# Re-paced weight staging: five chunks per steady iteration across the sync, scalar and GpSimd queues, with a matching tail

A Trainium2 kernel in raw Bass, reviewed for correctness before it was run.

## The reference

~~~python
import numpy as np
import jax
import jax.numpy as jnp
def _softmax(x, axis=-1):
    return jax.nn.softmax(x, axis=axis)
def _gelu(x):
    return jax.nn.gelu(x, approximate=True)
def _silu(x):
    return jax.nn.silu(x)
def _sigmoid(x):
    return jax.nn.sigmoid(x)
def _layernorm(x, axis=-1, eps=1e-05):
    m = jnp.mean(x, axis=axis, keepdims=True)
    v = jnp.var(x, axis=axis, keepdims=True)
    return (x - m) / jnp.sqrt(v + eps)
def _scatter_add(tgt, idx, src, axis=0):
    return tgt.at[idx].add(src)
def _segment_sum(src, seg, n):
    return jax.ops.segment_sum(src, seg, n)
kernel_name = 'mk_seq_preln_d1_jaxref_r4_f75eec'
def setup_inputs(seed: int=0):
    np.random.seed(seed)
    _w = jnp.asarray
    def _L0_attn_setup():
        import jax, jax.numpy as jnp
        import numpy as np
        D_IN = 256
        D_OUT = 256
        key = jax.random.key(seed)
        kx, kq, kk, kv = jax.random.split(key, 4)
        x = jax.random.normal(kx, (4, 512, D_IN), dtype=jnp.float32)
        s = 1.0 / np.sqrt(D_IN)
        Wq = jax.random.uniform(kq, (D_IN, D_OUT), jnp.float32, -s, s)
        Wk = jax.random.uniform(kk, (D_IN, D_OUT), jnp.float32, -s, s)
        Wv = jax.random.uniform(kv, (D_IN, D_OUT), jnp.float32, -s, s)
        return {'x': x, 'Wq': Wq, 'Wk': Wk, 'Wv': Wv}
    _L0_attn_in = _L0_attn_setup()
    def _L0_ffn_setup():
        import jax, jax.numpy as jnp
        import numpy as np
        B, S, H = (2, 512, 256)
        E_ROUTED = 8
        TOP_K = 2
        I = 512
        key = jax.random.key(seed)
        ks = jax.random.split(key, 9)
        s = 0.02
        return {'x': jax.random.normal(ks[0], (B, S, H), dtype=jnp.float32), 'shared_gate': jax.random.normal(ks[1], (I, H), dtype=jnp.float32) * s, 'shared_up': jax.random.normal(ks[2], (I, H), dtype=jnp.float32) * s, 'shared_down': jax.random.normal(ks[3], (H, I), dtype=jnp.float32) * s, 'gate_w': jax.random.normal(ks[4], (E_ROUTED, H, I), dtype=jnp.float32) * s, 'up_w': jax.random.normal(ks[5], (E_ROUTED, H, I), dtype=jnp.float32) * s, 'down_w': jax.random.normal(ks[6], (E_ROUTED, I, H), dtype=jnp.float32) * s, 'router_w': jax.random.normal(ks[7], (E_ROUTED, H), dtype=jnp.float32) * s, 'routing_bias': jnp.zeros((E_ROUTED,), dtype=jnp.float32)}
    _L0_ffn_in = _L0_ffn_setup()
    _d = {'L0_attn_x': _L0_attn_in['x'], 'L0_attn_Wq': _L0_attn_in['Wq'], 'L0_attn_Wk': _L0_attn_in['Wk'], 'L0_attn_Wv': _L0_attn_in['Wv'], 'L0_ffn_shared_gate': _L0_ffn_in['shared_gate'], 'L0_ffn_shared_up': _L0_ffn_in['shared_up'], 'L0_ffn_shared_down': _L0_ffn_in['shared_down'], 'L0_ffn_gate_w': _L0_ffn_in['gate_w'], 'L0_ffn_up_w': _L0_ffn_in['up_w'], 'L0_ffn_down_w': _L0_ffn_in['down_w'], 'L0_ffn_router_w': _L0_ffn_in['router_w'], 'L0_ffn_routing_bias': _L0_ffn_in['routing_bias']}
    _x0 = _d['L0_attn_x']
    _d['L0_attn_x'] = jax.random.normal(jax.random.fold_in(jax.random.key(seed), 1), (8, 512, 256), dtype=_x0.dtype)
    del _x0
    return _d
def reference(L0_attn_x, L0_attn_Wq, L0_attn_Wk, L0_attn_Wv, L0_ffn_shared_gate, L0_ffn_shared_up, L0_ffn_shared_down, L0_ffn_gate_w, L0_ffn_up_w, L0_ffn_down_w, L0_ffn_router_w, L0_ffn_routing_bias):
    def _L0_attn_ref(x, Wq, Wk, Wv):
        import jax, jax.numpy as jnp
        import numpy as np
        D_IN = 256
        D_OUT = 256
        n = x.shape[1]
        q = jnp.einsum('bnd,de->bne', x, Wq)
        k = jnp.einsum('bnd,de->bne', x, Wk)
        v = jnp.einsum('bnd,de->bne', x, Wv)
        scores = jnp.einsum('bqe,bke->bqk', q, k)
        causal = jnp.tril(jnp.ones((n, n), dtype=bool))
        scores = jnp.where(causal, scores, -jnp.inf)
        attn = jax.nn.softmax(scores / jnp.sqrt(jnp.float32(k.shape[-1])), axis=-1)
        return jnp.einsum('bqk,bke->bqe', attn, v)
    def _L0_ffn_ref(x, shared_gate, shared_up, shared_down, gate_w, up_w, down_w, router_w, routing_bias):
        import jax, jax.numpy as jnp
        import numpy as np
        B, S, H = (2, 512, 256)
        E_ROUTED = 8
        TOP_K = 2
        I = 512
        b, s, h = x.shape
        shared = jnp.einsum('bsi,hi->bsh', jax.nn.silu(jnp.einsum('bsh,ih->bsi', x, shared_gate)) * jnp.einsum('bsh,ih->bsi', x, shared_up), shared_down)
        logits = jnp.einsum('bsh,eh->bse', x, router_w) + routing_bias
        probs = jax.nn.sigmoid(logits)
        scores, indices = jax.lax.top_k(probs, TOP_K)
        scores = scores / jnp.sum(scores, axis=-1, keepdims=True)
        t = b * s
        xf = x.reshape(t, h)
        idx = indices.reshape(t, TOP_K)
        sc = scores.reshape(t, TOP_K)
        w = jnp.zeros((t, E_ROUTED), dtype=x.dtype)
        w = w.at[jnp.arange(t)[:, None], idx].add(sc)
        g = jax.nn.silu(jnp.einsum('th,ehi->tei', xf, gate_w))
        u = jnp.einsum('th,ehi->tei', xf, up_w)
        combined = jnp.einsum('tei,eih,te->th', g * u, down_w, w)
        return shared + combined.reshape(b, s, h)
    x = L0_attn_x
    x = x + _L0_attn_ref(_layernorm(x, axis=-1), L0_attn_Wq, L0_attn_Wk, L0_attn_Wv)
    x = x + _L0_ffn_ref(_layernorm(x, axis=-1), L0_ffn_shared_gate, L0_ffn_shared_up, L0_ffn_shared_down, L0_ffn_gate_w, L0_ffn_up_w, L0_ffn_down_w, L0_ffn_router_w, L0_ffn_routing_bias)
    return x
_drawn_inputs = setup_inputs
def setup_inputs(seed=0):
    import zlib
    import numpy as np
    out = dict(_drawn_inputs(seed))
    spreads = {'L0_ffn_routing_bias': (0.0, 0.8)}
    factors = {'L0_ffn_gate_w': 3.398,
     'L0_ffn_up_w': 3.355,
     'L0_ffn_down_w': 3.355,
     'L0_ffn_router_w': 3.923,
     'L0_ffn_shared_gate': 2.858,
     'L0_ffn_shared_up': 2.692,
     'L0_ffn_shared_down': 2.703}
    for name, (base, spread) in spreads.items():
        noise = np.random.default_rng([zlib.crc32(name.encode()), seed]).standard_normal(out[name].shape)
        drawn = base * np.exp(spread * noise) if base else spread * noise
        out[name] = jnp.asarray(drawn.astype(out[name].dtype))
    for name, factor in factors.items():
        out[name] = (out[name] * factor).astype(out[name].dtype)
    return out
~~~

## The kernel before

This version passed the check below.

Parts that the change does not touch are left out, as marked.

~~~python
from contextlib import ExitStack
import concourse.bass as bass
from concourse import mybir
F32 = mybir.dt.float32
F16 = mybir.dt.float16
U8 = mybir.dt.uint8
BF16 = mybir.dt.bfloat16
I32 = mybir.dt.int32
ALU = mybir.AluOpType
ACT = mybir.ActivationFunctionType
X = mybir.AxisListType.X
ds = bass.ds
P = 128
B, S, D = 8, 512, 256
T = B * S
E, TOPK, I = 8, 2, 512
NB = S // P
KD = D // P
KI = I // P
NP = NB * (NB + 1) // 2
TT = 256
HP = P // 2
UNITS = (TOPK * T - E) // HP + E
PAIRS = (TOPK * T // HP - 3 * E) // 4
HALVES = E - 1
QUADS = (TOPK * T // HP - 7 * E) // 8
MORE = PAIRS - 2 * QUADS
EARLY = 2 * (QUADS - 1)
SINGLES = (UNITS - 4 * PAIRS - HALVES) // 2
TAB = PAIRS + SINGLES + HALVES
EPS = 1e-5
WS = 16.0
NEG = -1e30
FAR = float(1 << 20)
MAT = KD * I
WJ = 3 * MAT
CH = WJ // 4
CHUNKS = 4
REG = T + P
SPARE = E * REG
ROWS = (E + 1) * REG
RW = 2 * D + 2 * (1 + E)
RC = RW // 2
SHARED = T // TT
GROUPS = PAIRS // 2
FILL = 3
FIRST_ADDS = (("pair", 0), ("single", 0), ("single", 1), ("pair", 1), ("single", 2), ("single", 3), ("single", 4),
              ("pair", 2))
FIRST_SINGLES, FIRST_HALF = 6, 2
# ... lines 50 to 59 left out
ALL_ADDS, ADDED = added()
# ... lines 61 to 89 left out
def build(nc, x, wq_t, wk_t, wv, w_all, router, bias, out):
    with ExitStack() as ctx:
        ctx.enter_context(nc.allow_low_precision(reason="sums of whole numbers below 2^24, written as int32"))
        def sb(name, width, dt):
            return ctx.enter_context(nc.sbuf_tensor(name, [P, width], dt))
        def sem(name):
            return ctx.enter_context(nc.semaphore(name))
        rows = nc.dram_tensor("rows", [ROWS, RC], I32, kind="Internal").ap()
# ... lines 98 to 182 left out
        bank = [ctx.enter_context(nc.psum_tensor(f"bank{i}", [P, 512], F32)) for i in range(8)]
        G, U, Y = [bank[0], bank[2]], [bank[1], bank[3]], bank[4]
        PT0, PT1, PT2 = bank[5], bank[6], bank[7]
        GS, US, YS = bank[6], bank[7], bank[5]
        T_BANK, V_BANK, S_BANK, PV_BANK = (PT0, PT1), (U[0], U[1]), (G[1], PT0, PT1, PT2), (G[0], PT2)
# ... lines 188 to 235 left out
        dn_mm = sem("dn_mm")
        y_read, y_first = sem("y_read"), sem("y_first")
        xt_in = [sem("xt_in0"), sem("xt_in1")]
        xs_in = [sem("xs_in0"), sem("xs_in1")]
        ax_in = [sem(f"ax_in{i}") for i in range(4)]
        as_in = [sem(f"as_in{i}") for i in range(4)]
        gs_mm, ds_mm = sem("gs_mm"), sem("ds_mm")
        fs_tanh, fs_sg, fs_h, fs_hi, fs_lo = (sem(f"fs_{n}") for n in ("tanh", "sg", "h", "hi", "lo"))
        hs_in = sem("hs_in")
        ys_read = sem("ys_read")
        xh_in = [sem("xh_in0"), sem("xh_in1")]
        ah_in = [sem("ah_in0"), sem("ah_in1")]
        gh_mm, dh_mm, yh_read = sem("gh_mm"), sem("dh_mm"), sem("yh_read")
        fh_tanh, fh_sg, fh_h, fh_hi, fh_lo = (sem(f"fh_{n}") for n in ("tanh", "sg", "h", "hi", "lo"))
        y_out = sem("y_out")
        out_done = sem("out_done")
        sp_past, pool_past, dve_past, act_past = (sem(f"{n}_past") for n in ("sp", "pool", "dve", "act"))
        R_STEPS = 13
        LN_STEPS = 6
        T_STEPS, T2_STEPS, T3_STEPS = 20, 28, 26
        ROWS_PER = TOPK * NB * 16
        R_MASK = 7
        AW = 2 * (1 + E)
        def at(q):
            return q * (q + 1) // 2
        def p_parts(q):
            if q == 1:
                return phl1, 0
            return phl, (0, None, 2 * P, 8 * P)[q]
        def p_part(q, lo):
            t, o = p_parts(q)
            n = (q + 1) * P
            return t[:, o + lo * n:o + (lo + 1) * n]
        def scattered(b):
            return ROWS_PER * (b // 2 + 1)
        def xn2t_of(b):
            return xnt if b == B - 1 else (xn2t, xn2t_odd)[b % 2]
        def xnt_of(b):
            return xn2t_odd if b == 1 else xnt
        XN_BANK = (PT1, PT2)
        xnt4 = xnt[:, :].rearrange("p (n c r) -> p n c r", n=NB, r=P)
        def bank3(o):
            return o[:, :].rearrange("p (n r) -> p n r", r=P)
        def h_of_tile(t):
            return h_odd if isinstance(t, int) and t < SHARED and t % 2 else h
        def prefix_bank(r):
            return (Y, NB * E) if r == 0 else (PT1, 0) if r == B - 1 else (G[1], 0)
        def sidx_of(r):
            return stats[:, 0:TOPK * NB].bitcast(I32) if r == B - 1 else sidx[:, :]
        last_ident = xnrow[:, 0:2 * P].bitcast(F32)
        def y_part(ring, a):
            c = (ring % 2 * 2 + a) * D
            return ysb[ring // 2][:, c:c + D]
        PARTS = (Y, GS)
        LAST_CHUNKS = ((G[1], U[1]), (US, YS))
        def blk(t3):
            return t3.rearrange("p (n d) -> p n d", n=NB)
        def w_ap(j, part, off, n):
            at_ = part * WJ + off
            if isinstance(j, int):
                return w[:, j * (2 * WJ) + at_:j * (2 * WJ) + at_ + n]
            return w[:, :].bitcast(U8)[:, ds(j * (4 * WJ) + 2 * at_, 2 * n)].bitcast(F16)
        PASSES = ((0, 0), (0, 1), (1, 0))
        block = ctx.enter_context(nc.Block())
        @block.sync
        def _(sp):
            def x_load(b):
                if b < B:
                    sp.dma_start(blk(x1[:, b * NB * D:(b + 1) * NB * D]),
                                 x[b * S:(b + 1) * S, :].rearrange("(n p) d -> p n d", p=P)).then_inc(x_in[b], 16)
            def w_load(g):
                if g >= (E + 1) * CHUNKS:
                    return
                wait(sp, w_lo, g - 1)
                sp.dma_start(wst[:, (g % 2) * CH:(g % 2 + 1) * CH],
                             w_all[:, g * CH:(g + 1) * CH]).then_inc(w_in[g % 2], 16)
            def xn_transpose(b):
                if b >= B:
                    return
                if b != 1:
                    wait(sp, s_mm, NB * (1 if b == 2 else b))
                sp.wait_ge(xn_lo, b)
                sp.dma_start_transpose(xnt_of(b)[:, :].rearrange("p (n r) -> p n r", r=P),
                                       xnrow[:, :]).then_inc(xnt_in, 16)
            def xn2_transpose(b, h2):
                if b < 0:
                    return
                dst = xn2t_of(b)
                if h2 == 0:
                    wait(sp, gu_mm, 4 * b - 4)
                sp.wait_ge(xn2_lo, 2 * b + h2 + 1)
                for n in (2 * h2, 2 * h2 + 1):
                    sp.dma_start_transpose(
                        dst[:, n * 4 * P:(n + 1) * 4 * P].rearrange("p (c r) -> p c r", r=P),
                        xrow[b % 2][:, n * RW:n * RW + 2 * D]).then_inc(xn2t_in[b % 2], 16)
            def p_transpose(b, q):
                wait(sp, pv_mm, 2 * b)
                sp.wait_ge(p_lo, NB * b + q + 1)
                t, o = p_parts(q)
                sp.dma_start_transpose(
                    ptr[:, 2 * P * at(q):2 * P * at(q + 1)].rearrange("p (n r) -> p n r", r=P),
                    t[:, o:o + 2 * P * (q + 1)]).then_inc(pt_in[q], 16)
            def out_base(b):
                if b < 0:
                    return
                sp.wait_ge(y_read, 2 * b + 2)
                sp.dma_start(out[ds(b * S, S), :].rearrange("(n p) d -> p n d", p=P),
                             blk(x1[:, ds(b * (NB * D), NB * D)])).then_inc(out_done, 16)
            x_load(0)
            sp.dma_start(v[:, 0:1024].bitcast(F32).rearrange("p (k d) -> p k d", k=KD),
                         wq_t.rearrange("(k p) d -> p k d", p=P)).then_inc(qk_in, 16)
            sp.dma_start(v[:, 1024:2048].bitcast(F32).rearrange("p (k d) -> p k d", k=KD),
                         wk_t.rearrange("(k p) d -> p k d", p=P)).then_inc(qk_in, 16)
            sp.dma_start(tt[:, 0:1024].bitcast(F32).rearrange("p (k d) -> p k d", k=KD),
                         wv.rearrange("(k p) d -> p k d", p=P)).then_inc(wv_in, 16)
            sp.dma_start(tt[:, 1024:1024 + 2 * KD * E].bitcast(F32).rearrange("p (k d) -> p k d", k=KD),
                         router.rearrange("(k p) d -> p k d", p=P)).then_inc(small_in, 16)
            sp.dma_start(biases[:, 0:E], bias.partition_broadcast(P)).then_inc(small_in, 16)
            x_load(1)
            w_load(0)
            x_load(2)
            x_load(3)
            w_load(1)
            sp.wait_ge(c_dve, 2)
            sp.dma_start(out[T:T + P, :], p32[:, 0:D]).then_inc(dump_in, 16)
            xn_transpose(1)
            w_load(2)
            w_load(3)
            p_transpose(0, 0)
            x_load(4)
            p_transpose(0, 1)
            p_transpose(0, 2)
            p_transpose(0, 3)
            xn_transpose(2)
            w_load(4)
            w_load(5)
            p_transpose(1, 0)
            p_transpose(1, 1)
            p_transpose(1, 2)
            w_load(6)
            p_transpose(1, 3)
            x_load(5)
            w_load(7)
            xn2_transpose(0, 0)
            xn2_transpose(0, 1)
            w_load(8)
            xn_transpose(3)
            p_transpose(2, 0)
            w_load(9)
            xn2_transpose(1, 0)
            p_transpose(2, 1)
            w_load(10)
            xn2_transpose(1, 1)
            p_transpose(2, 2)
            p_transpose(2, 3)
            w_load(11)
            w_load(12)
            def iteration(i):
                out_base(i - 3)
                w_load(4 * i + 1)
                xn2_transpose(i - 1, 0)
                w_load(4 * i + 2)
                xn2_transpose(i - 1, 1)
                p_transpose(i, 0)
                xn_transpose(i + 1)
                p_transpose(i, 1)
                p_transpose(i, 2)
                p_transpose(i, 3)
                w_load(4 * i + 3)
                w_load(4 * i + 4)
                x_load(i + 3)
            for i in range(FILL, B - 1):
                iteration(i)
            w_load(29)
            xn2_transpose(6, 0)
            xn2_transpose(6, 1)
            p_transpose(7, 0)
            w_load(30)
            p_transpose(7, 1)
            p_transpose(7, 2)
            p_transpose(7, 3)
            w_load(31)
            w_load(32)
            w_load(33)
            out_base(4)
            w_load(34)
            w_load(35)
            def free_rows(read):
                gate(sp, gu_mm, read, sp_past)
            def free_aux(used):
                gate(sp, y_out, used, sp_past)
            def pair_row(n):
                return sp.value_load(start_tab[0:1, ds(place(n), 1)], min_val=0, max_val=ROWS - TT)
            def single_row(k):
                return sp.value_load(start_tab[0:1, ds(k + PAIRS, 1)], min_val=0, max_val=ROWS - P)
            def load_pair_rows(row, ring, read):
                slot = ring % 2
                free_rows(read)
                sp.dma_start_transpose(
                    xt[:, slot * 4 * TT:(slot + 1) * 4 * TT].rearrange("p (c r) -> p c r", r=TT),
                    rows[ds(row, TT), 0:D].bitcast(F16)).then_inc(xt_in[slot], 16)
            def load_pair_aux(row, ring, seen, used):
                gate(sp, ax_in[ring], seen, sp_past)
                free_aux(used)
                sp.dma_start(aux[:, ring * AW:(ring + 1) * AW].rearrange("p (a c) -> p a c", a=2),
                             rows[ds(row, TT), D:RC].rearrange("(a p) c -> p a c", p=P)
                             ).then_inc(ax_in[ring], 16)
            def load_single_rows(row, slot, read):
                gate(sp, gs_mm, read, sp_past)
                sp.dma_start_transpose(
                    xs_t[:, slot * 4 * P:(slot + 1) * 4 * P].rearrange("p (c r) -> p c r", r=P),
                    rows[ds(row, P), 0:D].bitcast(F16)).then_inc(xs_in[slot], 16)
            def load_single_aux(row, slot, seen, used):
                gate(sp, as_in[slot], seen, sp_past)
                free_aux(used)
                sp.dma_start(aux_s[:, slot * (1 + E):(slot + 1) * (1 + E)],
                             rows[ds(row, P), D:RC]).then_inc(as_in[slot], 16)
            def half_row(m):
                return sp.value_load(start_tab[0:1, ds(m + (PAIRS + SINGLES), 1)], min_val=0, max_val=ROWS - P)
            def load_half_rows(m):
                if m >= HALVES:
                    return
                gate(sp, gh_mm, m - 1, sp_past)
                sp.dma_start_transpose(
                    xh[:, m % 2 * 4 * P:(m % 2 + 1) * 4 * P].rearrange("p (c r) -> p c r", r=P),
                    rows[ds(half_row(m), P), 0:D].bitcast(F16)).then_inc(xh_in[m % 2], 16)
            def load_half_aux(m):
                if m >= HALVES:
                    return
                gate(sp, ah_in[m % 2], 16 * (m // 2), sp_past)
                free_aux(after("half", m - 2))
                sp.dma_start(aux_h[0:HP, m % 2 * (1 + E):(m % 2 + 1) * (1 + E)],
                             rows[ds(half_row(m), HP), D:RC]).then_inc(ah_in[m % 2], 16)
            def hs_transpose(k, slot):
                gate(sp, ds_mm, k - 1, sp_past)
                gate(sp, fs_lo, k + 1, sp_past)
                sp.dma_start_transpose(
                    ht[:, slot * 8 * P:(slot + 1) * 8 * P].rearrange("p (c r) -> p c r", r=P),
                    h_s[:, 0:4 * TT]).then_inc(hs_in, 16)
            def first_groups():
                load_single_rows(single_row(2), 0, 1)
                load_pair_rows(pair_row(2), 0, 2 * SHARED + 2)
                hs_transpose(0, 0)
                load_single_rows(single_row(3), 1, 2)
                load_single_aux(single_row(1), 1, 0, 0)
                load_pair_aux(pair_row(1), 1, 0, 0)
                hs_transpose(1, 1)
                load_single_rows(single_row(4), 0, 3)
                load_pair_rows(pair_row(3), 1, 2 * SHARED + 4)
                hs_transpose(2, 0)
                load_single_aux(single_row(2), 2, 0, 0)
                load_pair_aux(pair_row(2), 2, 0, 0)
# ... lines 488 to 538 left out
        def _(pool):
# ... lines 540 to 593 left out
            def xn2_low(b, h2):
# ... lines 595 to 598 left out
                cc.tensor_tensor(r0[:, :, D:2 * D], blk(xn32b)[:, 2 * h2:2 * h2 + 2], r0[:, :, 0:D],
                                 ALU.subtract).then_inc(xn2_lo, 1)
            def w_low(g):
                j, c = divmod(g, CHUNKS)
                pool.wait_ge(w_hi, g + 1)
                cc.tensor_tensor(w_ap(j, 1, c * CH, CH), wst[:, (g % 2) * CH:(g % 2 + 1) * CH],
                                 w_ap(j, 0, c * CH, CH), ALU.subtract).then_inc(w_lo, 1)
            def put_idx(b):
                if b < 0:
                    return
                if b < 2:
                    pool.wait_ge(rows_zero, 16)
                else:
                    pool.wait_ge(rows_in[b % 2], scattered(b - 2))
                cc.tensor_copy(xrow[b % 2][:, :].bitcast(I32).rearrange("p (n c) -> p n c", n=NB)[:, :, D],
                               tokidx[:, b * NB:(b + 1) * NB]).then_inc(idx_put, 1)
            def scatter(b, first, last):
                if b < 0:
                    return
                if first == 0:
                    pool.wait_ge(sidx_rdy, b + 1)
                    pool.wait_ge(xn2_lo, 2 * b + 2)
                    pool.wait_ge(idx_put, b + 1)
                for m in range(first, last):
                    n = m % NB
                    cc.indirect_dma_start(
                        rows, bass.IndirectOffsetOnAxis(ap=sidx_of(b)[:, m:m + 1], axis=0),
                        xrow[b % 2][:, n * RW:(n + 1) * RW].bitcast(I32), None).then_inc(rows_in[b % 2], 16)
            def zero_rows():
                pool.wait_ge(c_dve, 1)
                pool.wait_ge(c_pad, 1)
                cc.dma_start(rows.rearrange("(e r) c -> r e c", e=E + 1)[0:P],
                             xrow[0][:, 0:RW].bitcast(I32).unsqueeze(1).to_broadcast([P, E + 1, RC])
                             ).then_inc(rows_zero, 16)
            def last_identity():
                pool.wait_ge(xnt_in, 16 * (B - 1))
                cc.memset(last_ident, 0.0).then_inc(id_part, 1)
                pool.wait_ge(id_part, 1)
                cc.affine_select(out=last_ident, in_=last_ident, compare_op=ALU.not_equal, fill=1.0,
                                 base=0, pattern=[[-1, P]], channel_multiplier=1).then_inc(id_rdy, 1)
            def table_iota():
                for q in range(NB):
                    pool.wait_ge(pt_in[q], 16 * B)
                cc.iota(tio.rearrange("p (t e) -> p t e", t=PAIRS), pattern=[[1, PAIRS], [0, E]],
                        base=0, channel_multiplier=0, **imp).then_inc(tio_rdy, 1)
            rstd1(0)
            rstd1(1)
            zero_rows()
            rstd1(2)
            xn_low(1)
            w_low(0)
            put_idx(0)
            w_low(1)
            xn_low(2)
            rstd1(3)
            w_low(2)
            w_low(3)
            rstd2(0)
            w_low(4)
            w_low(5)
            xn2_low(0, 0)
            xn2_low(0, 1)
            w_low(6)
            xn_low(3)
            rstd2(1)
            rstd1(4)
            w_low(7)
            xn2_low(1, 0)
            put_idx(1)
            w_low(8)
            xn2_low(1, 1)
            scatter(0, 0, 3)
            w_low(9)
            scatter(0, 3, 5)
            w_low(10)
            scatter(0, 5, 8)
            w_low(11)
            rstd2(2)
            def iteration(i):
                xn2_low(i - 1, 0)
                w_low(4 * i)
                xn2_low(i - 1, 1)
                xn_low(i + 1)
                scatter(i - 2, 0, 2)
                rstd1(i + 2)
                scatter(i - 2, 2, 3)
                put_idx(i - 1)
                w_low(4 * i + 1)
                scatter(i - 2, 3, 5)
                w_low(4 * i + 2)
                scatter(i - 2, 5, 8)
                w_low(4 * i + 3)
                rstd2(i)
            for i in range(FILL, B - 1):
                iteration(i)
            put_idx(6)
            xn2_low(6, 0)
            scatter(5, 0, 1)
            xn2_low(6, 1)
            w_low(28)
            scatter(5, 1, 4)
            w_low(29)
            scatter(5, 4, 5)
            w_low(30)
            scatter(5, 5, 8)
            last_identity()
            rstd2(7)
            table_iota()
            put_idx(7)
            w_low(31)
            scatter(6, 0, 4)
            pool.wait_ge(lg_mm, B)
            scatter(6, 4, 6)
            scatter(7, 0, 4)
            scatter(6, 6, 8)
            w_low(32)
            w_low(33)
            scatter(7, 4, 8)
            w_low(34)
            w_low(35)
            def add_rows(index, part):
                cc.indirect_dma_start(out, bass.IndirectOffsetOnAxis(ap=index, axis=0), part, None,
                                      compute_op=ALU.add).then_inc(y_out, 16)
            def y_add(n):
                ring = n % 4
                gate(pool, y_read, n + (SHARED + 1), pool_past)
                gate(pool, ax_in[ring], 16 * (n // 4) + 16, pool_past)
                gate(pool, y_out, before("pair", n), pool_past)
                for a in range(2):
                    col = ring * AW + a * (1 + E)
                    add_rows(aux[:, col:col + 1], y_part(ring, a))
            def y_add_single(k):
                slot, cnt = (k, 16) if k < 4 else (k % 2, 16 * (k // 2))
                gate(pool, ys_read, k + 1, pool_past)
                gate(pool, as_in[slot], cnt, pool_past)
                gate(pool, y_out, before("single", k), pool_past)
                col = slot * (1 + E)
                add_rows(aux_s[:, col:col + 1], ysb_s[:, slot * D:(slot + 1) * D])
            def y_add_half(m):
                gate(pool, yh_read, m + 1, pool_past)
                gate(pool, ah_in[m % 2], 16 * (m // 2) + 16, pool_past)
                gate(pool, y_out, before("half", m), pool_past)
                col = m % 2 * (1 + E)
                add_rows(aux_h[0:HP, col:col + 1], yh[0:HP, m % 2 * D:(m % 2 + 1) * D])
            def group(i):
                y_add(2 * i - 1)
                if 0 <= i - FIRST_HALF - 1 < HALVES:
                    y_add_half(i - FIRST_HALF - 1)
                if i + 3 < SINGLES:
                    y_add_single(i + 3)
                y_add(2 * i)
            def add_parts(n):
                ring = n % 4
                pool.wait_ge(ax_in[ring], 16 * (n // 4) + 16)
                pool.wait_ge(y_out, before("pair", n))
                for a, (done, count) in enumerate(((y_first, n - (PAIRS - 3)), (y_read, n + (SHARED + 1)))):
                    pool.wait_ge(done, count)
                    col = ring * AW + a * (1 + E)
                    add_rows(aux[:, col:col + 1], y_part(ring, a))
            def first_groups():
                y_add(0)
                y_add_single(0)
                y_add_single(1)
                y_add(1)
                y_add_single(2)
                y_add_single(3)
                y_add_single(4)
                y_add(2)
            pool.wait_ge(out_done, 16 * B)
            pool.wait_ge(dump_in, 16)
            first_groups()
            for i in range(2, GROUPS - 1):
                group(i)
            y_add(PAIRS - 3)
            add_parts(PAIRS - 2)
            add_parts(PAIRS - 1)
        @block.scalar
        def _(act):
            a = nc.scalar
            def copy(o, i, scale=1.0):
                return a.activation(o, i, ACT.Copy, scale=scale)
            def w_scale(g):
                piece = wst[:, (g % 2) * CH:(g % 2 + 1) * CH]
                act.wait_ge(w_in[g % 2], 16 * (g // 2 + 1))
                copy(piece, piece, WS).then_inc(w_scaled, 1)
            def w_high(g):
                j, c = divmod(g, CHUNKS)
                act.wait_ge(w_scaled, g + 1)
                if g == E * CHUNKS:
                    act.wait_ge(gu_mm, 4 * (B - 3) + 4)
                    act.wait_ge(xn2_lo, 2 * B - 2)
# ... lines 790 to 905 left out
            router_high()
            w_scale(0)
            first_xn_high(1)
            first_xn_high(0)
            xn_normalise(1)
            w_scale(1)
            xn_high(1)
            w_high(0)
            t_high(0, 0)
            w_high(1)
            t_high(0, 1)
            v_high(0, 0)
# ... lines 918 to 928 left out
            t_high(1, 0)
            w_scale(2)
            t_high(1, 1)
            w_high(2)
            w_scale(3)
            w_high(3)
            exp_of(1, 0)
            p_high(1, 0)
            exp_of(1, 1)
            p_high(1, 1)
            exp_of(1, 2)
            p_high(1, 2)
            v_high(1, 0)
            v_high(1, 1)
            w_scale(4)
            w_high(4)
            t_high(2, 0)
            w_scale(5)
            exp_of(1, 3)
            p_high(1, 3)
            w_high(5)
            xn2_normalise(0, 0)
            xn2_high(0, 0)
            xn2_normalise(0, 1)
            t_high(2, 1)
            xn2_high(0, 1)
            w_scale(6)
            w_high(6)
            xn_normalise(3)
            xn_high(3)
            v_high(2, 0)
            exp_of(2, 0)
            v_high(2, 1)
            p_high(2, 0)
            exp_of(2, 1)
            w_scale(7)
            p_high(2, 1)
            w_high(7)
            logits_exp(0)
            xn2_normalise(1, 0)
            xn2_high(1, 0)
            w_scale(8)
            w_high(8)
            tanh(0, 0)
            xn2_normalise(1, 1)
            tanh(0, 1)
            xn2_high(1, 1)
            exp_of(2, 2)
            split_h(0, 0)
            p_high(2, 2)
            split_h(0, 1)
            t_high(3, 0)
            tanh(1, 0)
            exp_of(2, 3)
            p_high(2, 3)
            tanh(1, 1)
            w_scale(9)
            w_high(9)
            w_scale(10)
            logits_exp(1)
            w_high(10)
            split_h(1, 0)
            split_h(1, 1)
            xn_normalise(4)
            xn_high(4)
            w_scale(11)
            w_high(11)
            v_high(3, 0)
            t_high(3, 1)
            v_high(3, 1)
            w_scale(12)
            w_high(12)
            xn2_normalise(2, 0)
            def iteration(i):
                xn2_high(i - 1, 0)
                xn2_normalise(i - 1, 1)
                exp_of(i, 0)
                p_high(i, 0)
                xn2_high(i - 1, 1)
                tanh(2 * i - 4, 0)
                exp_of(i, 1)
                p_high(i, 1)
                exp_of(i, 2)
                p_high(i, 2)
                split_h(2 * i - 4, 0)
                tanh(2 * i - 4, 1)
                exp_of(i, 3)
                p_high(i, 3)
                w_scale(4 * i + 1)
                tanh(2 * i - 3, 0)
                split_h(2 * i - 4, 1)
                logits_exp(i - 1)
                w_high(4 * i + 1)
                w_scale(4 * i + 2)
                tanh(2 * i - 3, 1)
                w_high(4 * i + 2)
                xn_normalise(i + 2)
                split_h(2 * i - 3, 0)
                t_high(i + 1, 0)
                split_h(2 * i - 3, 1)
                t_high(i + 1, 1)
                w_scale(4 * i + 3)
                w_high(4 * i + 3)
                xn_high(i + 2)
                w_scale(4 * i + 4)
                w_high(4 * i + 4)
                v_high(i + 1, 0)
                xn2_normalise(i, 0)
                v_high(i + 1, 1)
            for i in range(FILL, B - 1):
                iteration(i)
            xn2_high(6, 0)
            xn2_normalise(6, 1)
            exp_of(7, 0)
            p_high(7, 0)
            xn2_high(6, 1)
            tanh(10, 0)
            exp_of(7, 1)
            p_high(7, 1)
            exp_of(7, 2)
            p_high(7, 2)
            exp_of(7, 3)
            tanh(10, 1)
            split_h(10, 0)
            p_high(7, 3)
            w_scale(29)
            tanh(11, 0)
            split_h(10, 1)
            logits_exp(6)
            w_high(29)
            w_scale(30)
            tanh(11, 1)
            split_h(11, 0)
            w_high(30)
            split_h(11, 1)
            w_scale(31)
            tanh(12, 0)
            w_high(31)
            tanh(12, 1)
            xn2_normalise(7, 0)
            xn2_high(7, 0)
            split_h(12, 0)
            xn2_normalise(7, 1)
            xn2_high(7, 1)
            split_h(12, 1)
            tanh(13, 0)
            last_xn2_t_high(1)
            w_scale(32)
            last_xn2_t_high(0)
            tanh(13, 1)
            w_scale(33)
            split_h(13, 0)
            logits_exp(7)
            w_high(32)
            w_high(33)
            tanh(14, 0)
            split_h(13, 1)
            tanh(14, 1)
            split_h(14, 0)
            tanh(15, 0)
            split_h(14, 1)
            tanh(15, 1)
            split_h(15, 0)
            split_h(15, 1)
            w_scale(34)
            w_high(34)
            w_scale(35)
            w_high(35)
            numbers = {}
            def expert(entry):
                if entry not in numbers:
                    numbers[entry] = act.value_load(w_tab[0:1, ds(place(entry), 1)], min_val=0, max_val=E)
                return numbers[entry]
            def score(cols, j, at_):
                return cols.bitcast(U8)[:, ds(j * 4 + 4 * at_, 4)].bitcast(F32)
            def y_copy(n, ring, cnt, free):
                j = expert(n)
                gate(act, ax_in[ring], cnt, act_past)
                gate(act, y_out, free, act_past)
                gate(act, dn_mm, n * 2 + (2 * SHARED + 2), act_past)
                for c in range(2):
                    ins = a.activation(y_part(ring, c), Y[:, c * D:(c + 1) * D],
                                       ACT.Copy, scale=score(aux[:, :], j, ring * AW + c * (1 + E)))
                ins.then_inc(y_read, 1)
            def y_copy_single(k, slot, cnt, free):
                j = expert(PAIRS + k)
                gate(act, as_in[slot], cnt, act_past)
                gate(act, y_out, free, act_past)
                gate(act, ds_mm, k + 1, act_past)
                a.activation(ysb_s[:, slot * D:(slot + 1) * D], YS[:, 0:D], ACT.Copy,
                             scale=score(aux_s[:, :], j, slot * (1 + E))).then_inc(ys_read, 1)
            def single_h(k):
                act.wait_ge(gs_mm, k + 1)
                wait(act, fs_lo, k)
                a.activation(th_s[:, 0:512], GS[:, :], ACT.Tanh, scale=0.5 / WS).then_inc(fs_tanh, 1)
                act.wait_ge(fs_h, k + 1)
                wait(act, hs_in, 16 * k)
                copy(h_s[:, 0:512], th_s[:, 0:512]).then_inc(fs_hi, 1)
            def first_groups():
                ffn_half(SHARED, 0)
                ffn_half(SHARED, 1)
                single_h(0)
                ffn_half(SHARED + 1, 0)
                single_h(1)
                act.wait_ge(tab, T_STEPS)
                act.wait_ge(tab2, T2_STEPS)
                y_copy(0, 0, 16, 0)
                y_copy_single(0, 0, 16, 0)
                single_h(2)
                ffn_half(SHARED + 1, 1)
                y_copy_single(1, 1, 16, 0)
                ffn_half(SHARED + 2, 0)
                y_copy(1, 1, 16, 0)
                single_h(3)
                y_copy_single(2, 2, 16, 0)
                ffn_half(SHARED + 2, 1)
                single_h(4)
                ffn_half(SHARED + 3, 0)
                y_copy_single(3, 3, 16, 0)
                act.wait_ge(tab3, T3_STEPS)
                y_copy(2, 2, 16, 0)
                single_h(5)
                ffn_half(SHARED + 3, 1)
                y_copy_single(4, 0, 32, 48)
            def y_copy_half(m):
                slot = m % 2
                j = expert(PAIRS + SINGLES + m)
                gate(act, ah_in[slot], 16 * (m // 2) + 16, act_past)
                gate(act, y_out, after("half", m - 2), act_past)
                gate(act, dh_mm, m + 1, act_past)
                a.activation(yh[0:HP, slot * D:(slot + 1) * D], YS[0:HP, 0:D], ACT.Copy,
                             scale=score(aux_h[0:HP, :], j, slot * (1 + E))).then_inc(yh_read, 1)
            def half_h(m):
                act.wait_ge(gh_mm, m + 1)
                wait(act, fh_lo, m)
                a.activation(th_h, GS[:, 0:TT], ACT.Tanh, scale=0.5 / WS).then_inc(fh_tanh, 1)
# ... lines 1165 to 1223 left out
        def _(dve):
# ... lines 1225 to 1438 left out
            CNT = PT2[0:1, 0:E]
# ... lines 1440 to 1836 left out
        def _(pe):
# ... lines 1838 to 2019 left out
            def shared_gate_up(t, half):
                c, i = divmod(t, 2)
                if t == 0 and half == 0:
                    pe.wait_ge(w_lo, CHUNKS)
                if i == 0:
                    if half == 0:
# ... lines 2026 to 2314 left out
            pe.wait_ge(tab, T_STEPS)
            pe.wait_ge(w_lo, (E + 1) * CHUNKS)
            first_groups()
            pe.wait_ge(tab3, T3_STEPS)
# ... lines 2319 to 2321 left out
def kernel(**inputs):
# ... lines 2323 to 2343 left out
    aps = {n: nc.dram_tensor(n, a.shape, F32, kind="ExternalInput").ap() for n, a in arrays.items()}
    out = nc.dram_tensor("out", (T + P, D), F32, kind="ExternalOutput").ap()
# ... lines 2346 to 2349 left out
~~~

## The change

The weights arrive in 36 chunks through a two-slot staging buffer: loaded by the sync queue, scaled and rounded to a high part by the scalar engine, and subtracted to a low part by GpSimd. The change raises the pace in the steady loop from four chunks per iteration to five, with `g = 5 * i - 2` as the first chunk of iteration `i`. All expert chunks up to 31 are then staged before the last batch. Only chunks 32 to 35 remain in the tail, where they are spread between the last shared tiles and the scatters.

~~~diff
--- before.py
+++ after.py
@@ -302,8 +302,10 @@
             def x_load(b):
                 if b < B:
                     sp.dma_start(blk(x1[:, b * NB * D:(b + 1) * NB * D]),
                                  x[b * S:(b + 1) * S, :].rearrange("(n p) d -> p n d", p=P)).then_inc(x_in[b], 16)
+            def first_chunk(i):
+                return 5 * i - 2
             def w_load(g):
                 if g >= (E + 1) * CHUNKS:
                     return
                 wait(sp, w_lo, g - 1)
@@ -389,33 +391,35 @@
             p_transpose(2, 2)
             p_transpose(2, 3)
             w_load(11)
             w_load(12)
+            w_load(13)
             def iteration(i):
+                g = first_chunk(i)
                 out_base(i - 3)
-                w_load(4 * i + 1)
+                w_load(g + 1)
                 xn2_transpose(i - 1, 0)
-                w_load(4 * i + 2)
                 xn2_transpose(i - 1, 1)
                 p_transpose(i, 0)
+                w_load(g + 2)
                 xn_transpose(i + 1)
                 p_transpose(i, 1)
                 p_transpose(i, 2)
                 p_transpose(i, 3)
-                w_load(4 * i + 3)
-                w_load(4 * i + 4)
+                w_load(g + 3)
+                if g + 4 < E * CHUNKS:
+                    w_load(g + 4)
                 x_load(i + 3)
+                if g + 5 < E * CHUNKS:
+                    w_load(g + 5)
             for i in range(FILL, B - 1):
                 iteration(i)
-            w_load(29)
             xn2_transpose(6, 0)
             xn2_transpose(6, 1)
             p_transpose(7, 0)
-            w_load(30)
             p_transpose(7, 1)
             p_transpose(7, 2)
             p_transpose(7, 3)
-            w_load(31)
             w_load(32)
             w_load(33)
             out_base(4)
             w_load(34)
@@ -673,47 +677,46 @@
             w_low(10)
             scatter(0, 5, 8)
             w_low(11)
             rstd2(2)
+            w_low(12)
             def iteration(i):
+                g = 5 * i - 2
                 xn2_low(i - 1, 0)
-                w_low(4 * i)
                 xn2_low(i - 1, 1)
                 xn_low(i + 1)
                 scatter(i - 2, 0, 2)
+                w_low(g)
                 rstd1(i + 2)
                 scatter(i - 2, 2, 3)
                 put_idx(i - 1)
-                w_low(4 * i + 1)
+                w_low(g + 1)
                 scatter(i - 2, 3, 5)
-                w_low(4 * i + 2)
+                w_low(g + 2)
                 scatter(i - 2, 5, 8)
-                w_low(4 * i + 3)
+                w_low(g + 3)
                 rstd2(i)
+                if g + 4 < E * CHUNKS:
+                    w_low(g + 4)
             for i in range(FILL, B - 1):
                 iteration(i)
             put_idx(6)
             xn2_low(6, 0)
             scatter(5, 0, 1)
             xn2_low(6, 1)
-            w_low(28)
-            scatter(5, 1, 4)
-            w_low(29)
-            scatter(5, 4, 5)
-            w_low(30)
-            scatter(5, 5, 8)
+            w_low(31)
+            scatter(5, 1, 8)
             last_identity()
             rstd2(7)
             table_iota()
             put_idx(7)
-            w_low(31)
             scatter(6, 0, 4)
+            w_low(32)
             pool.wait_ge(lg_mm, B)
             scatter(6, 4, 6)
+            w_low(33)
             scatter(7, 0, 4)
             scatter(6, 6, 8)
-            w_low(32)
-            w_low(33)
             scatter(7, 4, 8)
             w_low(34)
             w_low(35)
             def add_rows(index, part):
@@ -999,40 +1002,44 @@
             w_scale(12)
             w_high(12)
             xn2_normalise(2, 0)
             def iteration(i):
+                g = 5 * i - 2
                 xn2_high(i - 1, 0)
                 xn2_normalise(i - 1, 1)
                 exp_of(i, 0)
                 p_high(i, 0)
                 xn2_high(i - 1, 1)
+                w_scale(g)
                 tanh(2 * i - 4, 0)
                 exp_of(i, 1)
                 p_high(i, 1)
                 exp_of(i, 2)
                 p_high(i, 2)
                 split_h(2 * i - 4, 0)
+                w_high(g)
                 tanh(2 * i - 4, 1)
                 exp_of(i, 3)
                 p_high(i, 3)
-                w_scale(4 * i + 1)
+                w_scale(g + 1)
                 tanh(2 * i - 3, 0)
                 split_h(2 * i - 4, 1)
                 logits_exp(i - 1)
-                w_high(4 * i + 1)
-                w_scale(4 * i + 2)
+                w_high(g + 1)
+                w_scale(g + 2)
                 tanh(2 * i - 3, 1)
-                w_high(4 * i + 2)
+                w_high(g + 2)
                 xn_normalise(i + 2)
                 split_h(2 * i - 3, 0)
                 t_high(i + 1, 0)
                 split_h(2 * i - 3, 1)
                 t_high(i + 1, 1)
-                w_scale(4 * i + 3)
-                w_high(4 * i + 3)
+                w_scale(g + 3)
+                w_high(g + 3)
                 xn_high(i + 2)
-                w_scale(4 * i + 4)
-                w_high(4 * i + 4)
+                if g + 4 < E * CHUNKS:
+                    w_scale(g + 4)
+                    w_high(g + 4)
                 v_high(i + 1, 0)
                 xn2_normalise(i, 0)
                 v_high(i + 1, 1)
             for i in range(FILL, B - 1):
@@ -1050,21 +1057,18 @@
             exp_of(7, 3)
             tanh(10, 1)
             split_h(10, 0)
             p_high(7, 3)
-            w_scale(29)
             tanh(11, 0)
             split_h(10, 1)
             logits_exp(6)
-            w_high(29)
-            w_scale(30)
             tanh(11, 1)
             split_h(11, 0)
-            w_high(30)
+            w_scale(32)
             split_h(11, 1)
-            w_scale(31)
+            w_high(32)
             tanh(12, 0)
-            w_high(31)
+            w_scale(33)
             tanh(12, 1)
             xn2_normalise(7, 0)
             xn2_high(7, 0)
             split_h(12, 0)
@@ -1072,16 +1076,15 @@
             xn2_high(7, 1)
             split_h(12, 1)
             tanh(13, 0)
             last_xn2_t_high(1)
-            w_scale(32)
+            w_high(33)
             last_xn2_t_high(0)
             tanh(13, 1)
-            w_scale(33)
             split_h(13, 0)
             logits_exp(7)
-            w_high(32)
-            w_high(33)
+            w_scale(34)
+            w_high(34)
             tanh(14, 0)
             split_h(13, 1)
             tanh(14, 1)
             split_h(14, 0)
@@ -1089,10 +1092,8 @@
             split_h(14, 1)
             tanh(15, 1)
             split_h(15, 0)
             split_h(15, 1)
-            w_scale(34)
-            w_high(34)
             w_scale(35)
             w_high(35)
             numbers = {}
             def expert(entry):
~~~

## The check

The check is the build for the chip, then a run in the instruction-level simulator with its race detector on. The run must end, and the outputs must be finite and agree with the reference within bounds. The ways it can end:

A. it passes
B. a data race: two accesses to the same memory (SBUF, PSUM or DRAM) that nothing orders, a PSUM bank conflict among them
C. a semaphore race: a wait that different increments can meet, or an increment or clear that is not ordered with a wait and can change what the wait sees
D. deadlock or hang: instructions wait on each other for ever, whether the build finds the cycle, the simulator stops, or the run times out
E. NaN or inf turns up in an output or on the way
F. wrong values: finite, but they differ from the reference by more than the check allows
G. a read of memory that was never written or still holds another tile's data, or an access out of bounds
H. the build refuses the kernel: no space, an operand or instruction that the hardware rules do not allow, or a check of the builder such as low-precision accumulation
I. the chip stops the program with an error

## The review, before the run

The riskiest object is the staging buffer `wst` (two halves, chunk `g` in half `g % 2`) with its counter `w_lo`. The chain is as follows.
- `w_load(g)` waits `wait(sp, w_lo, g - 1)`.
- `w_scale(g)` waits `w_in[g % 2]` at `16 * (g // 2 + 1)`.
- `w_high(g)` waits `w_scaled` at `g + 1`.
- `w_low(g)` waits `w_hi` at `g + 1` and increments `w_lo`.

The load gate is sound only if the n-th increment of `w_lo` belongs to chunk n-1, so each queue must run each chunk exactly once and in order.

**Counts per queue, with g = 13, 18, 23, 28 for i = 3..6**
- Sync: 0..13 before the loop. The loop adds 14..18, 19..23, 24..28 and 29..31, because the guards stop 32 and 33. The tail adds 32..35. Each chunk appears once.
- Scalar: 0..12 before the loop. The loop adds 13..17, 18..22, 23..27 and 28..31. The tail adds 32, 33, 34, 35. Each chunk appears once.
- GpSimd: 0..11, then `w_low(12)`. The loop adds 13..17, 18..22, 23..27. At i = 6 the unguarded `w_low(g)` to `w_low(g + 3)` give 28, 29, 30, 31. The tail then calls `w_low(31)` again after `xn2_low(6, 1)`, then 32..35. Chunk 31 runs twice, so there are 37 increments.

**What the second `w_low(31)` breaks**
- Its own wait, `w_hi >= 32`, is already met, so it does not block. It reads `wst` half 1. `w_load(33)` writes half 1 and waits only for `w_lo >= 32`, which the first `w_low(31)` supplies.
- The sync queue also waits for `xn2_lo` 14 and `p_lo` 32 before that load. The first comes from GpSimd before the repeat. The visible GpSimd stream makes no `p_lo` increment. Nothing shown orders the repeated read before the DMA write, even if the read usually comes first in time.
- From there `w_lo` is one too high. `w_load(34)` waits for 33, which the repeat supplies, not `w_low(32)`. It overwrites half 0 while chunk 32 may still be unscaled, unsplit or unsubtracted. `w_low(32)` sits behind `scatter(6, 0, 4)`, which needs the routing of batch 6. The intervening `out_base(4)` needs only `y_read` 10.
- `w_load(35)` waits for 34, which is now `w_low(32)`, so chunk 33 is exposed in the same way.
- The PE wait `pe.wait_ge(w_lo, (E + 1) * CHUNKS)` is met by `w_low(34)`, so the expert matmuls may read the low part of chunk 35 before it is written.
- `w_in[0]` can receive the increments of loads 32 and 34 with no order against the wait in `w_scale(32)`. By the Trainium skill's DMA page, two DMAs in flight on one semaphore can satisfy a wait before the first has landed. This is a semaphore race as well, but it comes after the conflict at `w_load(33)`.

**Checked and less worrying**
- Deadlock: `w_load(15)` now stands before `p_transpose(3, 1)` and needs `w_low(13)`. That needs `w_high(13)` (after `split_h(2, 0)`) and `scatter(1, 0, 2)`. On the scalar queue `tanh(2, 0)` already precedes `exp_of(3, 1)`, so no cycle is visible. The vector and PE orders are hidden.
- The extra increment cannot block anything, since all waits on `w_lo` are lower bounds.
- `w_high(32)` moved ahead of `xn2_normalise(7, 0)`. Its guards `gu_mm` 24 and `xn2_lo` 14 remain and are reachable there. Whether the region is also used by batch 7 cannot be seen.
- Shapes, dtypes and the arithmetic of each step are unchanged, so the build rules should hold. Repeating the subtraction on intact data gives the same bits, so the harm comes from the count and the buffer reuse.

The least trustworthy place is the tail `w_low(31)` together with the `w_lo` gates of loads 33 to 35. The first unordered pair is the repeated GpSimd read of `wst` half 1 against the DMA write of chunk 33. The next is chunk 34 over chunk 32.

Chances: A 2%, B 77%, C 11%, D 4%, E 1%, F 3%, G 1%, H 1%, I 0%.

Forecast: B

## The result

The version failed with a data race.

~~~text
RaceCondition: Single-core race (core 0)
WRITE(wst) without proper synchronization with prior op READ(wst) which is Pool instruction #141, but this WRITE is only synchronized with Pool instructions through #140. The current op is SDMA packets on HWDGE queue of SP (qSPDynamicHW) engines 0,1,2,3,4,5,6,7,8,9,10,11,12,13,14,15 (#118 on engine 0).
Prior Instruction I-2354 :  PL TensorTensor wait:S[w_hi]>=32 out=[dt.float16@w_set+48384:[[55296, 128], [1, 768]]] in=[dt.float32@wst_set+768:[[1536, 128], [1, 768]], dt.float16@w_set+45312:[[55296, 128], [1, 768]]] op=AluOpType.subtract  update:S[w_lo]++1
Current Instruction I-299 :  SP DMACopy wait:S[w_lo]>=32 out=[dt.float32@wst_set+768:[[1536, 128], [1, 768]]] in=[dt.float32@w_all_set+25344:[[27648, 128], [1, 768]]] queue=qSPDynamicHW mode=Copy oob_is_err=True cce_op=AluOpType.bypass single_packet=False ant_dge_precooked=True  update:S[w_in1]+=16
~~~

## The repair

A later version passed the same check. Against the failing version:

~~~diff
--- before.py
+++ after.py
@@ -697,19 +697,18 @@
                 rstd2(i)
                 if g + 4 < E * CHUNKS:
                     w_low(g + 4)
             for i in range(FILL, B - 1):
                 iteration(i)
             put_idx(6)
             xn2_low(6, 0)
             scatter(5, 0, 1)
             xn2_low(6, 1)
-            w_low(31)
             scatter(5, 1, 8)
             last_identity()
             rstd2(7)
             table_iota()
             put_idx(7)
             scatter(6, 0, 4)
             w_low(32)
             pool.wait_ge(lg_mm, B)
             scatter(6, 4, 6)
~~~

## Why

**The fault.** The change moves the weight chunks to five per trip on three queues, and GpSimd runs one chunk twice. In the steady loop `g = 5 * i - 2`, so the last trip, `i = 6`, has `g = 28`. Its four unguarded calls `w_low(g)`, `w_low(g + 1)`, `w_low(g + 2)` and `w_low(g + 3)` cover chunks 28 to 31. The guard `if g + 4 < E * CHUNKS:` correctly stops 32. The tail then calls `w_low(31)` again, after `xn2_low(6, 1)`. The sync and scalar queues each run chunk 31 once.

**The message, by arithmetic.** `CH` is 768 and one expert takes `2 * WJ = 6144` columns of `w`. Chunk 31 is `j = 7, c = 3`. Its high part starts at 7 * 6144 + 3 * 768 = 45312, and its low part lies `WJ = 3072` further, at 48384. Both are the offsets of the prior instruction, which waits `S[w_hi]>=32`. The current instruction reads `w_all_set+25344`, and 25344 / 768 = 33, so it is `w_load(33)`. Both touch `wst_set+768`, the half of the odd chunks.

**Which of the two runs.** `w_load(33)` waits `S[w_lo]>=32`. Chunks 0 to 31 have already made 32 increments when the loop's own `w_low(31)` completes. That wait therefore orders the load after the first read of chunk 31, not after the repeat.

Of the sync queue's printed waits on GpSimd before this load, another one reaches further into the GpSimd stream. `xn2_transpose(6, 1)` waits `xn2_lo` at 14, an increment made by `xn2_low(6, 1)`, which stands just before the repeat in the tail. That fits the tool's numbers: synchronised through Pool #140, racing with #141.

**What follows from the count.** `w_lo` ends at 37, so each later gate on it in the printed code is one short.
- `w_load(34)` waits for 33, which the repeat supplies in place of `w_low(32)`.
- `w_load(35)` waits for 34, which is `w_low(32)` in place of `w_low(33)`.
- The PE wait `pe.wait_ge(w_lo, (E + 1) * CHUNKS)` is met by `w_low(34)`.

The run stopped at the first conflict, so these are read from the code and not run.

**The repair.** It deletes one line, the `w_low(31)` of the tail, and changes nothing else. GpSimd then runs chunks 0 to 35 once each and in order. The n-th increment of `w_lo` belongs to chunk n - 1 again, and `w_lo >= 32` means that the only GpSimd read of chunk 31 is done. The gates of loads 34 and 35 and the PE wait return to their meaning with the same line. This is a cure and not a silencing: the surplus reader and the surplus increment are both gone. That version passed the same check, so the new pace, its guards and the moved tail needed no other change to pass it.

**What stays open.** The run does not show whether the load would in fact have landed before or during the repeated read. Nor does it show whether the later shortfalls would have given wrong values.

## On a chip

Yes, it could do harm: a load that lands early makes the repeated subtraction write a wrong low part for chunk 31, and through the surplus count the gate of load 34 no longer waits for `w_low(32)`, so chunk 34 may overwrite chunk 32 before it has been read, unless code that is left out orders the two. This rests on the code and on the Trainium skill's page "Trainium Architecture — The Big Picture", by which engines are ordered only through semaphores. How often the timing would permit it is not shown.

## The review in hindsight

The review was right in letter, cause and first conflicting pair. The deciding step was to list the chunks of each queue with real values of `g`: "At i = 6 the unguarded `w_low(g)` to `w_low(g + 3)` give 28, 29, 30, 31. The tail then calls `w_low(31)` again".

It then put the repeat against the gate of the next load into the same half, `w_lo >= 32`, and asked whether any other wait of the sync queue covered it. It noted that the `xn2_lo` wait at 14 is met "before the repeat", and the tool's "through #140" fits that.

One claim went further than the visible code. That `w_in[0]` takes the increments of loads 32 and 34 "with no order against the wait in `w_scale(32)`" depends in part on who increments `y_read`, which is left out for batch 4. The run neither confirms nor refutes it. The deadlock doubt was rightly kept small: the repaired version keeps the same order of loads and passed.

## What to carry to other kernels

When a change of pace moves work between a loop and its tail, write out for every queue the list of items it runs, with the last trip's numbers. Where the gates count items, check that each item appears exactly once and in the same order on all queues. A repeated item whose own wait is already met does not block on it, but its extra increment can let every later lower-bound wait on that counter pass one increment early. The repeat is also a second reader that a gate counted for the first one does not cover.
